# A change to a kernel

A Trainium2 kernel in raw Bass. Each change is traced through the code before it is run; then its result is given, and at the end why.

## The inputs

From the reference program:

~~~python
kernel_name = 'mk_macaron_d2_jaxref_r4_8089a6'
~~~

The reference program's inputs, by name, type and shape:

~~~text
L0_attn_x: float32 [4, 1024, 256]
L0_attn_wq: float32 [256, 256]
L0_attn_wk: float32 [256, 256]
L0_attn_wv: float32 [256, 256]
L0_attn_wgq: float32 [256, 128]
L0_attn_wgk: float32 [256, 128]
L0_attn_wgv: float32 [256, 128]
L0_attn_r_out_w: float32 [128, 256]
L0_attn_gate_local_w: float32 [16, 16]
L0_attn_gate_remote_w: float32 [16, 16]
L0_attn_w_out: float32 [256, 256]
L0_ffn_w1: float32 [1024, 256]
L0_ffn_b1: float32 [1024]
L0_ffn_w2: float32 [256, 1024]
L0_ffn_b2: float32 [256]
L1_attn_w_qkv: float32 [768, 256]
L1_attn_w_proj: float32 [256, 256]
L1_attn_b_proj: float32 [256]
L1_attn_rpe_q_table: float32 [16, 16, 63]
L1_attn_rpe_k_table: float32 [16, 16, 63]
L1_attn_rpe_v_table: float32 [16, 63, 16]
L1_ffn_weight: float32 [256, 256]
L1_ffn_ln_gamma: float32 [256]
L1_ffn_ln_beta: float32 [256]
~~~

## The kernel

This version passes the check below. Parts that the changes do not touch are left out, as marked.

~~~python
import numpy as np
import concourse.bass as bass
from concourse import mybir
from contextlib import ExitStack
F32 = mybir.dt.float32
F16 = mybir.dt.float16
ALU = mybir.AluOpType
ACT = mybir.ActivationFunctionType
AX = mybir.AxisListType
P = 128
B, S, D = 4, 1024, 256
NT = B * S // P
TPB = S // P
KD = D // P
HID = 1024
MH = HID // P
CT = 4
NC = NT // CT
CW = CT * P
ONE = 16
class Count:
    def __init__(self, sem, base=0, it=None, per=0):
        self.sem, self.k, self.it, self.per = sem, base, it, per
    def value(self):
        return ONE + self.k if self.it is None else ONE + self.it * self.per + self.k
def step(eng, ins, c):
    ins.then_inc(c.sem, 1)
    c.k += 1
    eng.wait_ge(c.sem, c.value())
def arm(sp, s):
    for x in s.values():
        sp.sem_inc(x, ONE)
def sems(nc, ctx, prefix, names):
    s = {n: nc.alloc_semaphore(f"{prefix}_{n}") for n in names.split()}
    def clear():
        with nc.Block() as block:
            @block.sync
            def _(sp):
                for x in s.values():
                    sp.sem_clear(x)
        for x in s.values():
            nc.release_semaphore(x)
    ctx.callback(clear)
    return s
STW = 1 + 4 * 6 + 4 * 2
def token_stats(nc, dve, rows, st, mv_out, n, c):
    sums = st[:, 1:25].rearrange("p (t s) -> p t s", t=4)
    agg = st[:, 25:33].rearrange("p (t s) -> p t s", t=4)
    for t in range(n):
        last = nc.vector.bn_stats(sums[:, t, :], rows[:, t, :])
    step(dve, last, c)
    nc.vector.memset(st[:, 0:1], 0.0)
    for t in range(n):
        last = nc.vector.bn_aggr(agg[:, t, :], sums[:, t, :])
    step(dve, last, c)
    step(dve, nc.vector.tensor_scalar(mv_out, agg[:, 0:n, :], 1.0, None, ALU.mult), c)
def prep_phase(nc, G, A):
    with ExitStack() as ctx:
        sb = lambda n, s, d=F32: ctx.enter_context(nc.sbuf_tensor(n, s, d))
# ... lines 60 to 68 left out
        pt = ctx.enter_context(nc.psum_tensor("pt0", [P, 4, 512], F32))
        pa = ctx.enter_context(nc.psum_tensor("pa0", [P, 512], F32))
# ... lines 71 to 73 left out
        def _(sp):
            arm(sp, s)
            sp.dma_start(G.x[:, :, :], A["x"].rearrange("b (t p) d -> p (b t) d", p=P)).then_inc(s["x_in"], 16)
            sp.dma_start(w1n[:, :, :], A["w1"].rearrange("(m p) d -> p m d", p=P)).then_inc(s["w1_in"], 16)
            sp.dma_start(w2n[:, :, :], A["w2"].rearrange("(k p) h -> p k h", p=P)).then_inc(s["w2_in"], 16)
            sp.dma_start(G.b1[:, :], A["b1"].rearrange("(m p) -> p m", p=P),
                         allow_slow_non_contiguous=True).then_inc(s["b_in"], 16)
            sp.dma_start(G.b2h[:, :], A["b2"].partition_broadcast(P)).then_inc(s["b_in"], 16)
            sp.wait_ge(s["b_in"], ONE + 32)
        @block.gpsimd
        def _(pool):
            nc.gpsimd.memset(G.ident[:, :], 0.0).then_inc(s["zero"], 1)
            nc.gpsimd.memset(G.ones[:, :], 1.0).then_inc(s["ones"], 1)
            pool.wait_ge(s["zero"], ONE + 1)
            nc.gpsimd.affine_select(out=G.ident[:, :], in_=G.ident[:, :], compare_op=ALU.not_equal, fill=1.0,
                                    base=0, pattern=[[-1, P]], channel_multiplier=1).then_inc(s["ident"], 1)
# ... lines 90 to 92 left out
            def do(ins):
                step(dve, ins, c)
            def sign(w, out, n):
                flat = pos[:, 0:n]
                do(nc.vector.tensor_scalar(flat, w, 0.0, None, ALU.is_lt))
                do(nc.vector.scalar_tensor_tensor(out, w, 0.0, flat, ALU.is_gt, ALU.subtract))
# ... lines 99 to 147 left out
def ffn_phase(nc, G, r):
    with ExitStack() as ctx:
        sb = lambda n, s, d=F32: ctx.enter_context(nc.sbuf_tensor(f"f{r}_{n}", s, d))
        ps = lambda n, s: ctx.enter_context(nc.psum_tensor(f"f{r}_{n}", s, F32))
# ... lines 152 to 167 left out
        OUT_PER = 7
        @block.sync
        def _(sp):
            arm(sp, s)
        @block.scalar
        def _(act):
            act.wait_ge(s["eps"], ONE + 1)
            nc.scalar.activation(sd[:, :], G.mv[:, :, 1], ACT.Sqrt, bias=eps[:, :]).then_inc(s["sd"], 1)
            with act.Fori(0, NC) as i:
                for k in range(KD):
                    act.wait_ge(s["xT"], ONE + i * KD + k + 1)
                    if k == 0:
                        act.wait_ge(s["H"], ONE + i * MH)
                    nc.scalar.activation(xhi[:, k, :], psT[:, k, :], ACT.Copy).then_inc(s["xhi"], 1)
                for m in range(MH):
                    act.wait_ge(s["H"], ONE + i * MH + m + 1)
# ... lines 184 to 188 left out
                    if m >= 2:
                        act.wait_ge(s["Y"], ONE + i * MH + m - 1)
                    nc.scalar.activation(hhi[:, m % 2, :], h[:, m % 2, :], ACT.Copy).then_inc(s["hhi"], 1)
        @block.vector
        def _(dve):
# ... lines 194 to 223 left out
            def hidden(i, m):
                if m < 2:
                    pe.wait_ge(s["h"], ONE + i * MH)
                else:
                    pe.wait_ge(s["h"], ONE + i * MH + m - 1)
                for k in range(KD):
                    for part, x in enumerate((xhi, xlo)):
                        last = nc.tensor.matmul(psH[:, m % 2, :], G.sw1T[:, k, m * P:m * P + P], x[:, k, :],
                                                start=(k + part == 0), stop=(k == KD - 1 and part == 1))
                last.then_inc(s["H"], 1)
            def down(i, m):
                pe.wait_ge(s["hlo"], ONE + i * MH + m + 1)
                for t in range(CT):
                    for part, x in enumerate((hhi, hlo)):
                        last = nc.tensor.matmul(psY[:, t, 0:D], x[:, m % 2, t * P:t * P + P], G.sw2T[:, m, :],
                                                start=(m + part == 0), stop=(m == MH - 1 and part == 1))
                last.then_inc(s["Y"], 1)
# ... lines 241 to 255 left out
NEG = -1e30
WIN = 64
NH, HD = 16, 16
HQ = NH // 4
LH, NL = 8, 64
CHUNK = S // NL
LW = 192
def rstd_phase(nc, G, name, eps_value):
    with ExitStack() as ctx:
        sd = ctx.enter_context(nc.sbuf_tensor(f"{name}_sd", [P, NT], F32))
        eps = ctx.enter_context(nc.sbuf_tensor(f"{name}_eps", [P, 1], F32))
# ... lines 267 to 269 left out
        def _(sp):
            arm(sp, s)
        @block.scalar
        def _(act):
            act.wait_ge(s["eps"], ONE + 1)
            nc.scalar.activation(sd[:, :], G.mv[:, :, 1], ACT.Sqrt, bias=eps[:, :]).then_inc(s["sd"], 1)
        @block.vector
        def _(dve):
            step(dve, nc.vector.memset(eps[:, :], eps_value), Count(s["eps"]))
            dve.wait_ge(s["sd"], ONE + 1)
            step(dve, nc.vector.reciprocal(G.rstd[:, :], sd[:, :]), Count(s["rstd"]))
def local_phase(nc, G, A):
    rstd_phase(nc, G, "a0n", 1e-5)
    with ExitStack() as ctx:
        sb = lambda n, s, d=F32: ctx.enter_context(nc.sbuf_tensor(f"a0_{n}", s, d))
        ps = lambda n, s: ctx.enter_context(nc.psum_tensor(f"a0_{n}", s, F32))
# ... lines 286 to 299 left out
        QT = sb("QT", [P, HQ, S])
        KT = sb("KT", [P, HQ, P + S])
        V = sb("V", [P, TPB, D])
        GQT = sb("GQT", [P, 2, S])
        GKT = sb("GKT", [P, 2, NL])
        GV = sb("GV", [P, LH // 2, 32])
# ... lines 306 to 312 left out
        PT = sb("PT", [P, 2, 1024])
# ... lines 314 to 323 left out
        R = ps("R", [P, 4, 512])
        Z = ps("Z", [P, 4, 512])
# ... lines 326 to 328 left out
        PROJ = ([("q", m, c) for c in range(2) for m in range(HQ)] + [("k", m, c) for c in range(2) for m in range(HQ)]
                + [("gq", m, c) for m in range(2) for c in range(2)] + [("v", t, 0) for t in range(0, TPB, 2)]
                + [("g", 0, 0), ("gate", 0, 0)])
        NPJ = len(PROJ)
        UNITS = [(t, hq) for t in range(TPB) for hq in range(HQ)]
        NU = len(UNITS)
        def pj_done(i, j):
            return i * ((NPJ + 1) // 2) + (j + 2) // 2, i * (NPJ // 2) + (j + 1) // 2
# ... lines 337 to 353 left out
        NWIN = 16 * (8 + 4 + 2 * NH)
# ... lines 355 to 393 left out
        def _(act):
            copy = lambda o_, i_: nc.scalar.activation(o_, i_, ACT.Copy)
            with act.Fori(0, B) as i:
# ... lines 397 to 403 left out
                for u in range(NU + 1):
# ... lines 405 to 414 left out
                    if u >= 1:
                        v = u - 1
                        act.wait_ge(s["T"], ONE + 2 * (i * NU + v) + 1)
                        if v >= 2:
                            act.wait_ge(s["O"], ONE + i * NU + v - 1)
                        copy(PT[:, v % 2, 0:512], Z[:, 0, :]).then_inc(s["PTa"], 1)
                for g in range(2):
                    if g == 0:
# ... lines 423 to 439 left out
        def _(dve):
            copy = lambda o_, i_: nc.vector.tensor_copy(o_, i_)
            def do(ins, name, value):
                ins.then_inc(s[name], 1)
                dve.wait_ge(s[name], ONE + value)
            dve.wait_ge(s["masks"], ONE + 1)
            with dve.Fori(0, B) as i:
# ... lines 447 to 461 left out
                for u in range(NU + 2):
# ... lines 463 to 473 left out
                    if 1 <= u <= NU:
                        v = u - 1
                        dve.wait_ge(s["T"], ONE + 2 * (i * NU + v) + 2)
                        if v >= 2:
                            dve.wait_ge(s["O"], ONE + i * NU + v - 1)
                        copy(PT[:, v % 2, 512:1024], Z[:, 1, :]).then_inc(s["PTd"], 1)
                    if u >= 2:
                        v = u - 2
# ... lines 482 to 536 left out
        def _(pe):
            pe.wait_ge(s["w_in"], ONE + NWIN)
            pe.wait_ge(s["masks"], ONE + 1)
            mm = nc.tensor.matmul
            with pe.Fori(0, B) as i:
                pe.wait_ge(s["xn"], ONE + i * TPB + TPB)
# ... lines 543 to 551 left out
                for j, (kind, m, c) in enumerate(PROJ):
# ... lines 553 to 556 left out
                    for k in range(KD):
                        fl = dict(start=k == 0, stop=k == KD - 1)
                        cols = slice(c * 512, c * 512 + 512)
                        if kind in ("q", "k", "gq"):
                            w = {"q": wq, "k": wk, "gq": wgq}[kind]
                            ins = mm(bank, w[:, k, 4 * m:4 * m + 4, :].rearrange("p h d -> p (h d)"), xT[:, k, cols], **fl)
                    if kind == "v":
                        for t in (m, m + 1):
                            for k in range(KD):
                                ins = mm(bank[:, (t - m) * D:(t - m) * D + D], xT[:, k, t * P:t * P + P], wv[:, k, :],
                                         start=k == 0, stop=k == KD - 1)
                    if kind == "g":
                        pe.wait_ge(s["pooled"], ONE + i * 3 + 3)
                        for mg in range(2):
                            for k in range(KD):
                                ins = mm(bank[:, mg * NL:mg * NL + NL],
                                         wgk[:, k, 4 * mg:4 * mg + 4, :].rearrange("p h d -> p (h d)"), xp[:, k, 0, :],
                                         start=k == 0, stop=k == KD - 1)
                        for k in range(KD):
                            ins = mm(bank[:, P:2 * P], xp[:, k, :, :].rearrange("p a n -> p (a n)"), wgv[:, k, :],
                                     start=k == 0, stop=k == KD - 1)
                    if kind == "gate":
                        for t in range(TPB):
                            for mq in range(HQ):
                                ins = mm(bank[:, t * 32:t * 32 + 32], QT[:, mq, t * P:t * P + P],
                                         gates[:, mq, :, :].rearrange("p a h -> p (a h)"),
                                         start=mq == 0, stop=mq == HQ - 1)
# ... lines 584 to 587 left out
                for u in range(NU + 2):
                    if u < NU:
# ... lines 590 to 592 left out
                        for c in range(4):
                            rows = slice(32 * c, 32 * c + HD)
                            ins = mm(R[:, c, 0:LW],
                                     QT[rows, hq, t * P:t * P + P], KT[rows, hq, t * P + WIN:t * P + WIN + LW],
                                     start=True, stop=True)
# ... lines 598 to 609 left out
                    if u >= 2:
# ... lines 611 to 616 left out
                        for c in range(4):
                            cols = slice((4 * hq + c) * HD, (4 * hq + c) * HD + HD)
                            if t > 0:
                                mm(Z[:, 2, c * HD:c * HD + HD], PT[:, v % 2, c * 256:c * 256 + P], V[:, t - 1, cols],
                                   start=True, stop=False)
                            ins = mm(Z[:, 2, c * HD:c * HD + HD], PT[:, v % 2, c * 256 + P:c * 256 + 256], V[:, t, cols],
                                     start=t == 0, stop=True)
                        ins.then_inc(s["O"], 1)
                pe.wait_ge(s["norm"], ONE + i * NU + NU)
                for g in range(2):
# ... lines 627 to 629 left out
                    for t in tiles:
# ... lines 631 to 633 left out
                        for h in range(LH):
                            rows = slice(32 * (h % 4), 32 * (h % 4) + HD)
                            at = (2 * q + h // 4) * NL
                            ins = mm(R[:, h % 4, at:at + NL], GQT[rows, h // 4, t * P:t * P + P],
                                     GKT[rows, h // 4, :], start=True, stop=True)
                        ins.then_inc(s["lS"], 1)
# ... lines 640 to 647 left out
                    for t in tiles:
# ... lines 649 to 651 left out
                        for a in range(LH // 2):
                            ins = mm(R[:, q, a * 32:a * 32 + 32], slT[:, q, a * P:a * P + P], GV[:, a, :],
                                     start=True, stop=True)
                        ins.then_inc(s["C"], 1)
# ... lines 656 to 659 left out
                    for t in tiles:
                        q, n = t % 4, i * TPB + t + 1
                        pe.wait_ge(s["Dev"], ONE + n)
                        mm(R[:, q, 0:D], remT[:, q, :], wr[:, :], start=True, stop=True).then_inc(s["E"], 1)
                    for t in tiles:
                        q, n = t % 4, i * TPB + t + 1
# ... lines 666 to 669 left out
                    for t in tiles:
                        q, n = t % 4, i * TPB + t + 1
                        pe.wait_ge(s["Fev"], ONE + n)
                        for k in range(KD):
                            ins = mm(R[:, q, 0:D], oT[:, q, k * P:k * P + P], wo[:, k, :],
                                     start=k == 0, stop=k == KD - 1)
                        ins.then_inc(s["out"], 1)
def bit_phase(nc, G, A, r, out=None):
    rstd_phase(nc, G, f"b{r}n", 1e-5)
    QB, CLIP = 128.0, float(np.float32(128.0 - 1e-5))
    with ExitStack() as ctx:
        sb = lambda n, sh, d=F32: ctx.enter_context(nc.sbuf_tensor(f"b{r}_{n}", sh, d))
        ps = lambda n, sh: ctx.enter_context(nc.psum_tensor(f"b{r}_{n}", sh, F32))
# ... lines 683 to 708 left out
        OUT_PER = 5
        @block.sync
        def _(sp):
            arm(sp, s)
            sp.dma_start(w[:, :, :], A["weight"].rearrange("(k p) d -> p k d", p=P)).then_inc(s["w_in"], 16)
            sp.dma_start(gm[:, :], A["gamma"].partition_broadcast(P)).then_inc(s["gb_in"], 16)
            sp.dma_start(bt[:, :], A["beta"].partition_broadcast(P)).then_inc(s["gb_in"], 16)
            sp.wait_ge(s["gb_in"], ONE + 32)
        @block.gpsimd
        def _(pool):
            pool.wait_ge(s["wsum"], ONE + 1)
            nc.gpsimd.partition_all_reduce(wall[:, :], wsum[:, :], P, bass.bass_isa.ReduceOp.add).then_inc(s["wall"], 1)
            pool.wait_ge(s["max1"], ONE + 1)
            nc.gpsimd.partition_all_reduce(gall[:, :], pmax[:, :], P, bass.bass_isa.ReduceOp.max).then_inc(s["gmax"], 1)
        @block.scalar
        def _(act):
            act.wait_ge(s["var"], ONE + 1)
            nc.scalar.activation(scl[:, :], tmp[:, :], ACT.Sqrt, bias=eps3[:, :]).then_inc(s["sd"], 1)
            with act.Fori(0, NC) as i:
                for k in range(KD):
                    act.wait_ge(s["xT"], ONE + i * KD + k + 1)
                    nc.scalar.activation(xhi[:, k, :], psT[:, k, :], ACT.Copy).then_inc(s["xhi"], 1)
        @block.vector
        def _(dve):
            c = Count(s["prep"])
            def do(ins):
                step(dve, ins, c)
# ... lines 736 to 752 left out
            with dve.Fori(0, NT) as t:
                cl = Count(s["prep"], base, t, 4)
                row = xn[:, t, :]
                step(dve, nc.vector.tensor_scalar(row, G.x[:, t, :], G.mv[:, t, 0:1], scl[:, bass.ds(t, 1)],
                                                  ALU.subtract, ALU.mult), cl)
                step(dve, nc.vector.tensor_tensor(row, row, gm[:, :], ALU.mult), cl)
                step(dve, nc.vector.tensor_tensor(row, row, bt[:, :], ALU.add), cl)
                step(dve, nc.vector.tensor_reduce(tmax[:, bass.ds(t, 1)], row, AX.X, ALU.max,
                                                  apply_absolute_value=True), cl)
            step(dve, nc.vector.tensor_reduce(pmax[:, :], tmax[:, :], AX.X, ALU.max), Count(s["max1"]))
# ... lines 763 to 768 left out
            with dve.Fori(0, NC) as i:
                cl = Count(s["xq"], 0, i, 2)
                dve.wait_ge(s["xT"], ONE + i * KD)
                step(dve, nc.vector.tensor_scalar(xq[:, :, :], xn[:, bass.ds(i * CT, CT), :], gi[:, :], CLIP,
                                                  ALU.mult, ALU.min), cl)
                step(dve, nc.vector.tensor_scalar(xq[:, :, :], xq[:, :, :], -CLIP, None, ALU.max), cl)
# ... lines 775 to 779 left out
                co = Count(s["out"], 0, i, OUT_PER)
                rows = G.x[:, bass.ds(i * CT, CT), :]
                step(dve, nc.vector.scalar_tensor_tensor(y[:, :, :], psY[:, :, 0:D], osc[:, :], rows, ALU.mult, ALU.add), co)
                step(dve, nc.vector.tensor_scalar(rows, y[:, :, :], 1.0, None, ALU.mult), co)
                token_stats(nc, dve, y, st, G.mv[:, bass.ds(i * CT, CT), :], CT, co)
                assert co.k == OUT_PER
        @block.tensor
# ... lines 787 to 803 left out
NM = 63
HALF = NM // 2
BW = 96
GW = 192
KPAD = B * S + 64
YW = 128
KQ = 70
PADW = 32 + S + 32
VW = HD + 1
LT, LV = 2, 3
def rel_phase(nc, G, A):
    rstd_phase(nc, G, "a1n", 1e-5)
    with ExitStack() as ctx:
        sb = lambda n, sh, d=F32: ctx.enter_context(nc.sbuf_tensor(f"a1_{n}", sh, d))
        V = sb("V", [P, NT, NH, VW])
# ... lines 819 to 822 left out
        QKD = nc.dram_tensor("a1_qk", [4, D, B * S], F16, kind="Internal").ap()
        END = nc.dram_tensor("a1_ends", [2, 2, 32, B * S], F16, kind="Internal").ap()
        GD = nc.dram_tensor("a1_bias", [B * S, NH, BW], F32, kind="Internal").ap()
        PW = nc.dram_tensor("a1_band", [B * S, NH, GW], F32, kind="Internal").ap()
        with ExitStack() as parts:
            psb = lambda n, sh, d=F32: parts.enter_context(nc.sbuf_tensor(f"a1_{n}", sh, d))
            QH = psb("QH", [P, KD, B * S], F16)
            QL = psb("QL", [P, KD, B * S], F16)
            KH = psb("KH", [P, KD, KPAD], F16)
            KL = psb("KL", [P, KD, KPAD], F16)
# ... lines 833 to 836 left out
def rel_project(nc, G, A, V, wpT, BDv, rvd, rv62, QH, QL, KH, KL, tabs, QKD, END):
    with ExitStack() as ctx:
        sb = lambda n, sh, d=F32: ctx.enter_context(nc.sbuf_tensor(f"a1p_{n}", sh, d))
        ps = lambda n, sh: ctx.enter_context(nc.psum_tensor(f"a1p_{n}", sh, F32))
# ... lines 841 to 859 left out
        def _(sp):
# ... lines 861 to 877 left out
            with sp.Fori(0, B) as b:
                for half in range(2):
                    sp.wait_ge(s["Elo"], ONE + b * 4 + half * 2 + 2)
                    for n in range(2):
                        sp.dma_start(END[n, :, :, bass.ds(b * S + half * CW, CW)].rearrange("l e t -> e l t"),
                                     ehl[:, n, :, :]).then_inc(s["e_out"], 16)
            sp.wait_ge(s["Qlo"], ONE + 4 * NC)
# ... lines 885 to 907 left out
        def _(act):
            with act.Fori(0, B) as b:
                for half in range(2):
                    n = b * 2 + half
                    for k in range(KD):
                        act.wait_ge(s["xT"], ONE + n * KD + k + 1)
                        nc.scalar.activation(xT[:, k, :], psT[:, k, :], ACT.Copy).then_inc(s["xTev"], 1)
                    for m in range(4):
                        act.wait_ge(s["Q"], ONE + n * 4 + m + 1)
                        act.wait_ge(s["E"], ONE + n * 2)
                        nc.scalar.activation(qf[:, m, :], psQ[:, m, :], ACT.Copy,
                                             scale=0.25 if m < 2 else 1.0).then_inc(s["Qf"], 1)
                    for t in range(CT):
                        act.wait_ge(s["V"], ONE + n * CT + t + 1)
                        nc.scalar.activation(V[:, n * CT + t, :, 0:HD],
                                             psQ[:, t, 0:D].rearrange("p (h d) -> p h d", h=NH),
                                             ACT.Copy).then_inc(s["Vev"], 1)
        @block.vector
        def _(dve):
            c = Count(s["tab"])
            def do(ins):
                step(dve, ins, c)
# ... lines 930 to 957 left out
            with dve.Fori(0, B) as b:
                for half in range(2):
                    n = b * 2 + half
                    dve.wait_ge(s["xT"], ONE + n * KD)
                    for t in range(CT):
                        nc.vector.tensor_scalar(xn[:, t, :], G.x[:, n * CT + t, :], G.mv[:, n * CT + t, 0:1],
                                                G.rstd[:, bass.ds(n * CT + t, 1)], ALU.subtract,
                                                ALU.mult).then_inc(s["xn"], 1)
                    for m in range(4):
                        dve.wait_ge(s["Qf"], ONE + n * 4 + m + 1)
                        if m < 2:
                            hi, lo = (a[:, m, bass.ds(n * CW, CW)] for a in (QH, QL))
                        else:
                            hi, lo = (a[:, m - 2, bass.ds(n * CW + 32, CW)] for a in (KH, KL))
                        ins = nc.vector.tensor_scalar(hi, qf[:, m, :], 1.0, None, ALU.mult)
                        ins.then_inc(s["Qhi"], 1)
# ... lines 974 to 983 left out
        def _(pe):
            mm = nc.tensor.matmul
            pe.wait_ge(s["w_in"], ONE + 32)
            for g in range(4):
# ... lines 988 to 994 left out
            with pe.Fori(0, B) as b:
                for half in range(2):
# ... lines 997 to 1005 left out
                    for m in range(4):
                        for k in range(KD):
                            ins = mm(psQ[:, m, :], wT[:, k, m * P:m * P + P], xT[:, k, :], start=k == 0, stop=k == KD - 1)
                        ins.then_inc(s["Q"], 1)
                    for t in range(CT):
                        pe.wait_ge(s["Qf"], ONE + n * 4 + t + 1)
                        for k in range(KD):
                            ins = mm(psQ[:, t, 0:D], xT[:, k, t * P:t * P + P], wT[:, k, 2 * D:3 * D],
                                     start=k == 0, stop=k == KD - 1)
                        ins.then_inc(s["V"], 1)
                    pe.wait_ge(s["Elo"], ONE + n * 2)
                    for m in range(2):
                        for k in range(KD):
                            ins = mm(psE[0:32, m, :], BDu[:, m, k, :, :].rearrange("p e h -> p (e h)"), qf[:, 2 * m + k, :],
                                     start=k == 0, stop=k == KD - 1)
                        ins.then_inc(s["E"], 1)
def rel_bias(nc, QH, QL, KH, KL, tabs, GD):
    with ExitStack() as ctx:
        Gt = ctx.enter_context(nc.sbuf_tensor("a1b_G", [P, 2, 32, 2, BW], F32))
        pq = ctx.enter_context(nc.psum_tensor("a1b_q", [P, 4, 512], F32))
        pk = ctx.enter_context(nc.psum_tensor("a1b_k", [P, 4, 512], F32))
        s = sems(nc, ctx, "a1b", "q qev k kev out0 out1")
        block = ctx.enter_context(nc.Block())
        TQH, TQL, TKH, TKL = tabs
        QB_, KB_ = 16, 12
        @block.sync
        def _(sp):
            arm(sp, s)
            with sp.Fori(0, KD) as m:
                for pair in range(4):
                    sp.wait_ge(s["kev"], ONE + (m * 4 + pair + 1) * KB_)
                    sp.dma_start(GD[:, bass.ds(8 * m + 2 * pair, 2), :].rearrange("(p r) h x -> p r (h x)", r=32),
                                 Gt[:, pair % 2, :, :, :].rearrange("p r h x -> p r (h x)")).then_inc(s[f"out{pair % 2}"], 16)
            for n in range(2):
                sp.wait_ge(s[f"out{n}"], ONE + 16 * 4)
        @block.scalar
        def _(act):
            with act.Fori(0, KD) as m:
                for pair in range(4):
                    n = m * 4 + pair
                    for r in range(QB_):
                        act.wait_ge(s[f"out{pair % 2}"], ONE + 16 * (m * 2 + pair // 2))
                        act.wait_ge(s["q"], ONE + n * QB_ + r + 1)
                        nc.scalar.activation(Gt[:, pair % 2, 2 * r:2 * r + 2, :, :].rearrange("p r h x -> p (r h x)"),
                                             pq[:, r % 4, 0:4 * BW], ACT.Copy).then_inc(s["qev"], 1)
        @block.vector
        def _(dve):
            with dve.Fori(0, KD) as m:
                for pair in range(4):
                    n = m * 4 + pair
                    for x in range(KB_):
                        dve.wait_ge(s["k"], ONE + n * KB_ + x + 1)
                        dve.wait_ge(s["qev"], ONE + (n + 1) * QB_)
                        for h in range(2):
                            g = Gt[:, pair % 2, :, h, 8 * x:8 * x + 8]
                            ins = nc.vector.tensor_tensor(
                                g, pk[:, x % 4, :].rearrange("p (x h r) -> p h r x", x=8, h=2)[:, h, :, :], g, ALU.add)
                        ins.then_inc(s["kev"], 1)
        @block.tensor
        def _(pe):
            mm = nc.tensor.matmul
            with pe.Fori(0, KD) as m:
                for pair in range(4):
                    n = m * 4 + pair
                    hs = slice(2 * pair, 2 * pair + 2)
                    for r in range(QB_):
# ... lines 1072 to 1075 left out
                        for e in range(2):
                            tok = 2 * r + e
                            for p, (a, w) in enumerate(((QH, TQH), (QL, TQH), (QH, TQL))):
                                ins = mm(pq[:, r % 4, 2 * BW * e:2 * BW * e + 2 * BW],
                                         a[:, bass.ds(m, 1), tok:tok + 32 * (P - 1) + 1:32].rearrange("p k t -> p (k t)"),
                                         w[:, bass.ds(m, 1), hs, 31 - tok:31 - tok + BW].rearrange("p k h x -> p (k h) x"),
                                         start=p == 0, stop=p == 2)
                        ins.then_inc(s["q"], 1)
                    for x in range(KB_):
# ... lines 1085 to 1088 left out
                        for e in range(8):
                            key = 8 * x + e
                            for p, (a, w) in enumerate(((KH, TKH), (KL, TKH), (KH, TKL))):
                                ins = mm(pk[:, x % 4, 64 * e:64 * e + 64],
                                         a[:, bass.ds(m, 1), key:key + 32 * (P - 1) + 1:32].rearrange("p k t -> p (k t)"),
                                         w[:, bass.ds(m, 1), hs, BW - 1 - key:BW - 1 - key + 32].rearrange("p k h x -> p (k h) x"),
                                         start=p == 0, stop=p == 2)
                        ins.then_inc(s["k"], 1)
def skewed(PW, I):
    pitch = NH * GW
    return bass.AP(PW.tensor, I * P * pitch + 1, [[S * pitch, B], [pitch + 1, P], [GW, NH], [1, 64]])
def rel_attend(nc, G, A, V, wpT, BDv, rvd, rv62, QKD, END, GD, PW):
    with ExitStack() as ctx:
        sb = lambda n, sh, d=F32: ctx.enter_context(nc.sbuf_tensor(f"a1c_{n}", sh, d))
        ps = lambda n, sh: ctx.enter_context(nc.psum_tensor(f"a1c_{n}", sh, F32))
# ... lines 1104 to 1109 left out
        lowf = sb("lowf", [P, P])
        Vs = sb("Vs", [P, 2, 2, TPB, VW])
        spare = sb("spare", [P, 1])
        nb = sb("nb", [P, 2])
        Pb = sb("Pb", [P, 4, PADW])
        PT = sb("PT", [P, 2, TPB, P])
# ... lines 1116 to 1118 left out
        RS = sb("RS", [P, TPB, NH])
        SD = sb("SD", [P, TPB, NH])
        XOT = sb("XOT", [P, TPB, NH // 2, P])
        Dt = sb("Dt", [P, TPB, NH, 64])
        DT = sb("DT", [P, NH // 2, P])
# ... lines 1124 to 1130 left out
        SP = ps("S", [P, 2, S])
        DG = ps("DG", [P, 512])
        TP = ps("T", [P, 2, 512])
        OP = ps("O", [P, 512])
        s = sems(nc, ctx, "a1c", "const qin0 qin1 gin0 gin1 bp_in S sel bias shift exp pw0 pw1 pw2 pw3 T Tev O Oev diag coll vals "
                 "din Dtr Dev Otr Dm comb Xtr Xev proj fin xz pools")
        block = ctx.enter_context(nc.Block())
        NS = 2 * TPB
        FIN = 11
        QIN, GIN = 16 * 16, 16 * 4
        TPT = NH // 2
        @block.sync
        def _(sp):
# ... lines 1144 to 1146 left out
            with sp.Fori(0, B) as b:
                with sp.Fori(0, TPT) as hp:
                    turn = b * TPT + hp
                    for hh in range(2):
                        h, toks = hp * 2 + hh, bass.ds(b * S, S)
                        rows = bass.ds(h * HD, HD)
                        inc = s[f"qin{hh}"]
                        sp.wait_ge(s["S"], ONE + turn * NS - TPB * (1 - hh))
                        for d in range(2):
                            for p in range(2):
                                at = 32 * d + 16 * p
                                sp.dma_start(Qs[at:at + HD, hh, :], QKD[p, rows, toks]).then_inc(inc, 16)
                                for K in (KLt, KRt):
                                    sp.dma_start(K[at:at + HD, hh, :], QKD[2 + d, rows, toks]).then_inc(inc, 16)
                        for e, K in enumerate((KLt, KRt)):
                            end = bass.ds(h + NH * e, 1)
                            sp.dma_start(Qs[64 + 2 * e:66 + 2 * e, hh, :],
                                         END[0, :, end, toks].rearrange("l e t -> (l e) t")).then_inc(inc, 16)
                            sp.dma_start(K[68:70, hh, :],
                                         END[1, :, end, toks].rearrange("l e t -> (l e) t")).then_inc(inc, 16)
                        sp.wait_ge(s["bias"], ONE + turn * NS - TPB * (1 - hh))
                        for g in range(4):
                            src = GD[toks, bass.ds(h, 1), :].rearrange("(i g r) h x -> g r i (h x)", g=4, r=32)
                            sp.dma_start(Gw[32 * g:32 * g + 32, hh, :, 32 * g:32 * g + BW],
                                         src[g]).then_inc(s[f"gin{hh}"], 16)
            sp.wait_ge(s["bp_in"], ONE + 16)
        @block.gpsimd
        def _(pool):
# ... lines 1175 to 1179 left out
            nc.gpsimd.memset(Gw[:, :, :, :], 0.0)
            nc.gpsimd.memset(XOT[:, :, :, :], 0.0)
            nc.gpsimd.memset(Vs[:, :, :, :, :], 0.0)
            step(pool, nc.gpsimd.memset(upf[:, :], 1.0), c)
            step(pool, nc.gpsimd.affine_select(out=KLt[:, :, :], in_=KLt[:, :, :], compare_op=ALU.is_ge, fill=0.0,
                                               base=65, pattern=[[0, 2], [0, S]], channel_multiplier=-1), c)
            step(pool, nc.gpsimd.affine_select(out=KRt[:, :, :], in_=KRt[:, :, :], compare_op=ALU.is_ge, fill=0.0,
                                               base=-66, pattern=[[0, 2], [0, S]], channel_multiplier=1), c)
            nc.gpsimd.affine_select(out=upf[:, :], in_=upf[:, :], compare_op=ALU.is_gt, fill=0.0, base=0,
                                    pattern=[[1, P]], channel_multiplier=-1).then_inc(s["const"], 1)
        FIRST, REST = range(LV), range(LV, NS + LV)
        @block.scalar
        def _(act):
            def steps(b, hp, ks, more):
                T = b * TPT + hp
                for k in ks:
                    if k >= LT and (k - LT < NS or more):
                        v = T * NS + k - LT
                        for half in range(2):
                            act.wait_ge(s["T"], ONE + 2 * v + half + 1)
                            if half == 0:
                                act.wait_ge(s["O"], ONE + v - 1)
                            nc.scalar.activation(PT[:, (k - LT) % 2, 4 * half:4 * half + 4, :].rearrange("p j q -> p (j q)"),
                                                 TP[:, half, :], ACT.Copy).then_inc(s["Tev"], 1)
                    if k < NS or more:
                        n = T * NS + k
                        act.wait_ge(s["shift"], ONE + n + 1)
                        act.wait_ge(s["T"], ONE + (n - 3) * 2)
                        act.wait_ge(s["diag"], ONE + n - 3)
                        act.wait_ge(s[f"pw{k % 4}"], ONE + 16 * (T * 4 + k // 4))
                        if k % TPB == 0:
                            act.wait_ge(s["coll"], ONE + 2 * T + k // TPB - 1)
                        nc.scalar.activation(Pb[:, k % 4, 32:32 + S], SP[:, k % 2, :], ACT.Exp,
                                             bias=nb[:, k % 2:k % 2 + 1],
                                             accum_out=rsl[:, k % NS:k % NS + 1]).then_inc(s["exp"], 1)
                    if k < NS or more:
                        act.wait_ge(s["exp"], ONE + n + 1)
                        I = k % TPB
                        act.dma_start(PW[bass.ds(b * S + I * P, P), bass.ds(hp * 2 + k // TPB, 1), :],
                                      Pb[:, k % 4, I * P:I * P + GW].unsqueeze(1)).then_inc(s[f"pw{k % 4}"], 16)
                    if k >= LV:
                        v = T * NS + k - LV
                        hh, I = (k - LV) // TPB, (k - LV) % TPB
                        act.wait_ge(s["O"], ONE + v + 1)
                        nc.scalar.activation(XOT[64 * hh:64 * hh + VW, I, bass.ds(hp, 1), :].rearrange("p a q -> p (a q)"),
                                             OP[64 * hh:64 * hh + VW, 0:P], ACT.Copy).then_inc(s["Oev"], 1)
            with act.Fori(0, B) as b:
                steps(b, 0, FIRST, True)
                with act.Fori(0, TPT - 1) as hp:
                    steps(b, hp, REST, True)
                steps(b, TPT - 1, REST, False)
                for q in range(4):
                    act.wait_ge(s[f"pw{q}"], ONE + 16 * 4 * TPT * (b + 1))
                for I in range(TPB):
                    act.dma_start(Dt[:, I, :, :], skewed(PW, I)[bass.ds(b, 1)].rearrange(
                        "b p h m -> (b p) h m")).then_inc(s["din"], 16)
                for I in range(TPB):
                    m = b * TPB + I
                    for half in range(2):
                        act.wait_ge(s["Dtr"], ONE + 2 * m + half + 1)
                        if half == 0:
                            act.wait_ge(s["Dm"], ONE + m)
                        nc.scalar.activation(DT[:, 4 * half:4 * half + 4, :].rearrange("p j q -> p (j q)"), TP[:, half, :],
                                             ACT.Copy).then_inc(s["Dev"], 1)
                    act.wait_ge(s["Xtr"], ONE + m + 1)
                    nc.scalar.activation(xoT[:, :], DG[:, 0:D], ACT.Copy).then_inc(s["Xev"], 1)
        @block.vector
        def _(dve):
            def do(ins, name, value):
                ins.then_inc(s[name], 1)
                dve.wait_ge(s[name], ONE + value)
            def steps(b, hp, ks, more):
                T = b * TPT + hp
                for k in ks:
                    if k < NS or more:
                        hh, I = k // TPB % 2, k % TPB
                        n = T * NS + k
                        p2 = k % 2
                        if I == 0:
                            dve.wait_ge(s[f"gin{hh}"], ONE + GIN * (T + k // NS + 1))
                        dve.wait_ge(s["S"], ONE + n + 1)
                        nc.vector.memset(spare[:, :], 0.0)
                        do(nc.vector.copy_predicated(SP[:, p2, I * P:I * P + P], upper[:, :], DG[:, 0:P]), "sel", n + 1)
                        w0, w1 = (32 if I == 0 else 0), (160 if I == TPB - 1 else GW)
                        band = SP[:, p2, I * P - 32 + w0:I * P - 32 + w1]
                        do(nc.vector.tensor_tensor(band, band, Gw[:, hh, I, w0:w1], ALU.add), "bias", n + 1)
                        dve.wait_ge(s["exp"], ONE + n - 1)
                        nc.vector.tensor_reduce(nb[:, p2:p2 + 1], SP[:, p2, :], AX.X, ALU.max,
                                                negate=True).then_inc(s["shift"], 1)
                    if k >= LT and (k - LT < NS or more):
                        v = T * NS + k - LT
                        I = (k - LT) % TPB
                        dve.wait_ge(s["exp"], ONE + v + 1)
                        dve.wait_ge(s["diag"], ONE + v)
                        nc.vector.tensor_tensor_reduce(out=junk[:, :], in0=Pb[:, (k - LT) % 4, 32 + I * P:32 + I * P + P],
                                                       in1=lowf[:, :], scale=1.0, scalar=0.0, op0=ALU.mult, op1=ALU.add,
                                                       accum_out=sdl[:, (k - LT) % NS:(k - LT) % NS + 1]
                                                       ).then_inc(s["diag"], 1)
                        if I == 0:
                            head, hh = T * 2 + (k - LT) // TPB, (k - LT) // TPB % 2
                            hv = hp * 2 + (k - LT) // TPB
                            dve.wait_ge(s["O"], ONE + v - TPB)
                            for one in range(2):
                                w = VW if one else HD
                                ins = nc.vector.tensor_scalar(Vs[:, hh, one, :, 0:w].unsqueeze(2),
                                                              V[:, bass.ds(b * TPB, TPB), bass.ds(hv, 1), 0:w], 1.0, None,
                                                              ALU.mult)
                            ins.then_inc(s["vals"], 1)
                        if I == TPB - 1:
                            head, hh = T * 2 + (k - LT) // TPB, (k - LT) // TPB
                            dve.wait_ge(s["diag"], ONE + v + 1)
                            for src, dst in ((rsl, RS), (sdl, SD)):
                                ins = nc.vector.tensor_scalar(dst[:, :, bass.ds(hp * 2 + hh, 1)],
                                                              src[:, hh * TPB:hh * TPB + TPB].unsqueeze(2), 1.0, None,
                                                              ALU.mult)
                            do(ins, "coll", head + 1)
            dve.wait_ge(s["const"], ONE + 1)
            nc.vector.tensor_copy(upper[:, :], upf[:, :])
            do(nc.vector.tensor_scalar(lowf[:, :], upf[:, :], -1.0, 1.0, ALU.mult, ALU.add), "xz", 1)
            with dve.Fori(0, B) as b:
                steps(b, 0, FIRST, True)
                with dve.Fori(0, TPT - 1) as hp:
                    steps(b, hp, REST, True)
                steps(b, TPT - 1, REST, False)
                for I in range(TPB):
                    m = b * TPB + I
                    cf = Count(s["fin"], I * FIN, b, TPB * FIN)
                    bc = lambda a: a.unsqueeze(2).to_broadcast([P, NH, HD])
                    f = lambda ins: step(dve, ins, cf)
                    sums = SP[:, I % 2, :].rearrange("p (h c) -> p h c", h=NH)
                    f(nc.vector.reciprocal(RS[:, I, :], RS[:, I, :]))
                    dve.wait_ge(s["Otr"], ONE + m + 1)
                    f(nc.vector.tensor_tensor(s0[:, :], sums[:, :, HD], SD[:, I, :], ALU.add))
                    f(nc.vector.tensor_tensor(t2[:, :, :], rvd[:, :, :], bc(s0[:, :]), ALU.mult))
                    f(nc.vector.tensor_tensor(t2[:, :, :], t2[:, :, :], sums[:, :, 0:HD], ALU.add))
                    dve.wait_ge(s["Dm"], ONE + m + 1)
                    f(nc.vector.tensor_tensor(t1[:, :, :], OP[:, 0:D].rearrange("p (h d) -> p h d", h=NH), t2[:, :, :], ALU.add))
                    f(nc.vector.tensor_tensor(t1[:, :, :], t1[:, :, :], bc(RS[:, I, :]), ALU.mult))
                    do(nc.vector.tensor_tensor(t1[:, :, :], t1[:, :, :], rv62[:, :, :], ALU.add), "comb", m + 1)
                    dve.wait_ge(s["proj"], ONE + m + 1)
                    f(nc.vector.tensor_tensor(row[:, 0, :], DG[:, D:2 * D], bp[:, :], ALU.add))
                    xrow = G.x[:, m, :]
                    f(nc.vector.tensor_tensor(row[:, 0, :], row[:, 0, :], xrow, ALU.add))
                    do(nc.vector.tensor_scalar(xrow, row[:, 0, :], 1.0, None, ALU.mult), "xz", 1 + m + 1)
                    token_stats(nc, dve, row, st, G.mv[:, bass.ds(m, 1), :], 1, cf)
                    assert cf.k == (I + 1) * FIN, cf.k
        @block.tensor
        def _(pe):
            mm = nc.tensor.matmul
            def steps(b, hp, ks, more):
                T = b * TPT + hp
                for k in ks:
                    if k < NS or more:
                        hh, I = k // TPB % 2, k % TPB
                        n = T * NS + k
                        if I == 0:
                            pe.wait_ge(s[f"qin{hh}"], ONE + QIN * (T + k // NS + 1))
                        pe.wait_ge(s["exp"], ONE + n - 1)
                        pe.wait_ge(s["sel"], ONE + n)
                        if ks is FIRST and k == 0:
                            pe.wait_ge(s["fin"], ONE + b * TPB * FIN)
                        q = Qs[:, hh, I * P:I * P + P]
                        edge = (I + 1) * P
                        cuts = [(KLt, 0, min(edge, 512)), (KLt, 512, edge), (KRt, edge, 512), (KRt, max(edge, 512), S)]
                        for K, lo, hi in cuts:
                            if lo < hi:
                                mm(SP[:, k % 2, lo:hi], q, K[:, hh, lo:hi], start=True, stop=True)
                        mm(DG[:, 0:P], q, KRt[:, hh, I * P:I * P + P], start=True, stop=True).then_inc(s["S"], 1)
                    if k >= LT and (k - LT < NS or more):
                        v = T * NS + k - LT
                        pe.wait_ge(s["exp"], ONE + v + 1)
                        for half in range(2):
                            pe.wait_ge(s["Tev"], ONE + 2 * v - 1 + half)
                            for q in range(4):
                                J = 4 * half + q
                                ins = nc.tensor.transpose(TP[:, half, q * P:q * P + P],
                                                          Pb[:, (k - LT) % 4, 32 + J * P:32 + J * P + P], G.ident[:, :])
                            ins.then_inc(s["T"], 1)
                    if k >= LV:
                        v = T * NS + k - LV
                        hh, I = (k - LV) // TPB, (k - LV) % TPB
                        pe.wait_ge(s["Tev"], ONE + 2 * v + 2)
                        pe.wait_ge(s["Oev"], ONE + v)
                        if I == 0:
                            pe.wait_ge(s["vals"], ONE + T * 2 + hh + 1)
                        for J in range(TPB):
                            ins = mm(OP[64 * hh:64 * hh + VW, 0:P], Vs[:, hh, int(J < I), J, :], PT[:, (k - LV) % 2, J, :],
                                     start=J == 0, stop=J == TPB - 1)
                        ins.then_inc(s["O"], 1)
            pe.wait_ge(s["const"], ONE + 1)
            with pe.Fori(0, B) as b:
                steps(b, 0, FIRST, True)
                with pe.Fori(0, TPT - 1) as hp:
                    steps(b, hp, REST, True)
                steps(b, TPT - 1, REST, False)
                pe.wait_ge(s["Oev"], ONE + (b + 1) * TPT * NS)
                pe.wait_ge(s["exp"], ONE + (b + 1) * TPT * NS)
                for I in range(TPB):
                    m = b * TPB + I
                    pe.wait_ge(s["fin"], ONE + (m - 1) * FIN)
                    for pair in range(NH // 2):
                        ins = nc.tensor.transpose(SP[:, I % 2, pair * P:pair * P + P], XOT[:, I, pair, :], G.ident[:, :])
                    ins.then_inc(s["Otr"], 1)
                    if I == 0:
                        pe.wait_ge(s["din"], ONE + 16 * TPB * (b + 1))
                    for half in range(2):
                        pe.wait_ge(s["Dev"], ONE + 2 * m - 1 + half)
                        for q in range(4):
                            pair = 4 * half + q
                            ins = nc.tensor.transpose(TP[:, half, q * P:q * P + P],
                                                      Dt[:, I, 2 * pair:2 * pair + 2, :].rearrange("p h m -> p (h m)"),
                                                      G.ident[:, :])
                        ins.then_inc(s["Dtr"], 1)
                    pe.wait_ge(s["Dev"], ONE + 2 * m + 2)
                    pe.wait_ge(s["comb"], ONE + m)
                    for pair in range(NH // 2):
                        ins = mm(OP[:, 32 * pair:32 * pair + 32], DT[:, pair, :], BDv[:, pair, :], start=True, stop=True)
                    ins.then_inc(s["Dm"], 1)
                    pe.wait_ge(s["comb"], ONE + m + 1)
                    pe.wait_ge(s["fin"], ONE + m * FIN)
                    x_out = t1[:, :, :].rearrange("p h d -> p (h d)")
                    for q in range(KD):
                        ins = nc.tensor.transpose(DG[:, q * P:q * P + P], x_out[:, q * P:q * P + P], G.ident[:, :])
                    ins.then_inc(s["Xtr"], 1)
                    pe.wait_ge(s["Xev"], ONE + m + 1)
                    for q in range(KD):
                        ins = mm(DG[:, D:2 * D], xoT[:, q * P:q * P + P], wpT[:, q, :], start=q == 0, stop=q == KD - 1)
                    ins.then_inc(s["proj"], 1)
class Globals:
    pass
def macaron_kernel(nc, A, out):
    with ExitStack() as ctx:
        sb = lambda n, s, d=F32: ctx.enter_context(nc.sbuf_tensor(n, s, d))
        G = Globals()
# ... lines 1414 to 1417 left out
        with ExitStack() as early:
            sb = lambda n, s, d=F32: early.enter_context(nc.sbuf_tensor(n, s, d))
# ... lines 1420 to 1431 left out
        s_out = ctx.enter_context(nc.semaphore("stored"))
        block = ctx.enter_context(nc.Block())
        @block.sync
        def _(sp):
            sp.dma_start(out.rearrange("b (t p) d -> p (b t) d", p=P), G.x[:, :, :]).then_inc(s_out, 16)
            sp.wait_ge(s_out, 16)
STOP = 99
PHASES = [lambda nc, G, A: ffn_phase(nc, G, 0), local_phase, lambda nc, G, A: ffn_phase(nc, G, 1),
          lambda nc, G, A: bit_phase(nc, G, A, 0),
          rel_phase, lambda nc, G, A: bit_phase(nc, G, A, 1)]
_INS = {'x': 'L0_attn_x', 'wq': 'L0_attn_wq', 'wk': 'L0_attn_wk', 'wv': 'L0_attn_wv', 'wgq': 'L0_attn_wgq',
# ... lines 1443 to 1447 left out
def kernel(**inputs):
# ... lines 1449 to 1454 left out
    for short, name in _INS.items():
        a = _np.ascontiguousarray(inputs[name])
        arrays[f"in_{name}_dram"] = a
        aps[short] = nc.dram_tensor(f"in_{name}_dram", a.shape, _mybir.dt.from_np(a.dtype), kind="ExternalInput").ap()
    out = nc.dram_tensor("out_0_dram", (4, 1024, 256), _mybir.dt.float32, kind="ExternalOutput").ap()
# ... lines 1460 to 1464 left out
~~~

## The check

Each version is built for the chip and then run in the instruction-level simulator with its race detector on. The run must end, and the outputs must be finite and agree with the reference within bounds. A version can fail by a data race, a semaphore race, a deadlock, NaN or inf, wrong values, a read of memory that it has not written, or a refusal by the build. The simulator fills memory that was never written with NaN and refuses most reads of bytes that still belong to an earlier tile.

## Change 1, to the kernel above

~~~diff
--- before.py
+++ after.py
@@ -1220,9 +1220,10 @@
                     if k >= LV:
                         v = T * NS + k - LV
                         hh, I = (k - LV) // TPB, (k - LV) % TPB
+                        at = 64 * hh + 32 * (I % 2)
                         act.wait_ge(s["O"], ONE + v + 1)
-                        nc.scalar.activation(XOT[64 * hh:64 * hh + VW, I, bass.ds(hp, 1), :].rearrange("p a q -> p (a q)"),
-                                             OP[64 * hh:64 * hh + VW, 0:P], ACT.Copy).then_inc(s["Oev"], 1)
+                        nc.scalar.activation(XOT[at:at + VW, I, bass.ds(hp, 1), :].rearrange("p a q -> p (a q)"),
+                                             OP[at:at + VW, 0:P], ACT.Copy).then_inc(s["Oev"], 1)
             with act.Fori(0, B) as b:
                 steps(b, 0, FIRST, True)
                 with act.Fori(0, TPT - 1) as hp:
@@ -1306,7 +1307,7 @@
                     cf = Count(s["fin"], I * FIN, b, TPB * FIN)
                     bc = lambda a: a.unsqueeze(2).to_broadcast([P, NH, HD])
                     f = lambda ins: step(dve, ins, cf)
-                    sums = SP[:, I % 2, :].rearrange("p (h c) -> p h c", h=NH)
+                    sums = SP[:, I % 2, :].rearrange("p (h c) -> p h c", h=NH)[:, :, 32 * (I % 2):32 * (I % 2) + VW]
                     f(nc.vector.reciprocal(RS[:, I, :], RS[:, I, :]))
                     dve.wait_ge(s["Otr"], ONE + m + 1)
                     f(nc.vector.tensor_tensor(s0[:, :], sums[:, :, HD], SD[:, I, :], ALU.add))
@@ -1358,12 +1359,13 @@
                     if k >= LV:
                         v = T * NS + k - LV
                         hh, I = (k - LV) // TPB, (k - LV) % TPB
+                        at = 64 * hh + 32 * (I % 2)
                         pe.wait_ge(s["Tev"], ONE + 2 * v + 2)
-                        pe.wait_ge(s["Oev"], ONE + v)
+                        pe.wait_ge(s["Oev"], ONE + v - 1)
                         if I == 0:
                             pe.wait_ge(s["vals"], ONE + T * 2 + hh + 1)
                         for J in range(TPB):
-                            ins = mm(OP[64 * hh:64 * hh + VW, 0:P], Vs[:, hh, int(J < I), J, :], PT[:, (k - LV) % 2, J, :],
+                            ins = mm(OP[at:at + VW, 0:P], Vs[:, hh, int(J < I), J, :], PT[:, (k - LV) % 2, J, :],
                                      start=J == 0, stop=J == TPB - 1)
                         ins.then_inc(s["O"], 1)
             pe.wait_ge(s["const"], ONE + 1)
~~~

### Trace

1. Hunks in order.
   - ACT: the source `OP` and target `XOT` rows move from `64 * hh` to `at = 64 * hh + 32 * (I % 2)`, 17 rows (`VW`). `O` and `Oev` counts are unchanged.
   - DVE: `sums`, a view of `SP[:, I % 2, :]`, is cut to columns `32 * (I % 2)` onward, 17 wide.
   - PE: matmul output goes to `OP[at:at + VW, 0:P]`, and the wait on `Oev` drops from `ONE + v` to `ONE + v - 1`.

2. Are the rows legal? `hh` is 0 or 1 and `I` runs 0 to 7, so `at` is 0, 32, 64 or 96, and the ranges are 0–16, 32–48, 64–80 and 96–112. Each stays in one quadrant. The Trainium skill's TensorE page allows column tiles starting at 0, 32, 64 and 96 when the output starts there. The moving operand has 128 columns, so an output row is 512 bytes in one bank. ACT reads and writes at the same start partition. Both operands are legal.

3. Do PE and ACT agree on `at`? Both derive `hh` and `I` from `k - LV` with the same `k`, and `v = T * NS + k - LV` matches. At k=3: v=0, hh=0, I=0, at=0. At k=4: at=32. At k=10: I=7, at=32. At k=11: hh=1, I=0, at=64. At k=18: I=7, at=96. ACT waits `O >= ONE + v + 1`, so it reads finished sums.

4. Does the relaxed wait let PE overwrite rows that ACT is still reading? `Oev >= ONE + v - 1` means copies 0 to v-2 are done, while copy v-1 may be in flight. Within a head, v-1 has the other parity, hence another quadrant; at v=1 PE writes 32–48 while ACT reads 0–16. At v=8 (at=64) the neighbour v=7 is at 32. At v=16, the next pair, at=0 and v=15 is at 96. The previous use of any quadrant is at least two turns back: v=2 reuses v=0, and the wait needs `Oev` 17, so copy 0 is done. Byte ranges never overlap unordered.

5. Same bank, though: is that a collision? All four ranges sit in the one bank of `OP`, and PE's write of v can overlap ACT's read of v-1. The Trainium skill's PSUM page says two engines on one bank collide per 32-partition quadrant, and that different quadrants ran clean. Adjacent turns always differ in quadrant, as step 4 lists. Does `start=J == 0` harm the neighbour? The same page has that clearing bits only, in the quadrants written; group v-1 has also ended in PE order.

6. Did the old wait protect anything else? `PT` reuse is held by `act.wait_ge(s["O"], ONE + v - 1)` on ACT, `TP` by `Tev`, `SP` by `exp` and `sel`, and `Vs` by `vals` against `O >= v - TPB`. For PE's read of `PT`, `Tev >= ONE + 2 * v + 2` remains. None of these needs the removed count.

7. First trip and ends. At v=0 the wait is 15, which `arm` meets at 16; PE has already passed `const`. Could a lower threshold deadlock? It only admits PE earlier. After the heads, PE waits `Oev >= ONE + (b + 1) * TPT * NS`, so all copies land before transposes read `XOT` and before `Dm` matmuls write `OP[:, 0:256]`. The next batch writes `OP` after PE's own `comb >= ONE + m + 1` wait, which covers DVE's read of `OP`.

8. Does the combine read the moved columns? The transpose of `XOT[:, I, pair, :]` puts partition p in column `pair * 128 + p`. With 64 columns per head, head 2*pair+hh has its sums at `32 * (I % 2)` to +16. For I=0 the view is 0–16; for I=1 it is 32–48; for I=7 it is 32–48. `sums[:, :, HD]` is index 16 of 17, the last, so in bounds. `0:HD` gives the values. Parity uses the same tile index `I` in all three places.

9. Are unused `XOT` rows clean? `memset(XOT[:, :, :, :], 0.0)` fills them all before `const`. Each `I` always uses the same rows, so no stale row appears in a later batch. ACT's overwrite in the next batch follows its wait on `Xtr`, which PE raises after that tile's transposes; matmuls complete in program order.

10. No fault was found. The riskiest new access is PE's write of turn v beside ACT's read of turn v-1 in one bank; `at = 64 * hh + 32 * (I % 2)` puts them in different quadrants, and `Oev >= ONE + v - 1` closes reuse. The remaining doubt is a checker that judges by whole bank. The forecast is a pass.

Verdict before the run: it passes the check (chance of passing: 84 in 100).

### Result

The version passed the check.

## Why change 1 passed

A near version failed with a data race:

~~~text
PsumBankConflict: PSUM bank conflict (core 0): Activation READ(a1c_O) and the earlier PE WRITE(a1c_O) both use PSUM bank 7, partitions 0-31, and nothing orders them: the earlier instruction is PE instruction #8901 and engine Activation is only synchronized with PE instructions through #8881.
Prior Instruction I-48466 :  PE Matmult out=[dt.float32@a1c_O_set+128:[[512, 17], [1, 128]]] in=[dt.float32@a1c_PT_set+1920:[[2048, 128], [1, 128]], dt.float32@a1c_Vs_set+119:[[544, 128], [1, 17]]] start_tensor_calc=False stop_tensor_calc=True tile_size=(128, 32) tile_position=(0, 0)  update:S[a1c_O]++1
[cut]
~~~

From that version to this one:

~~~diff
--- before.py
+++ after.py
@@ -1221,7 +1221,8 @@
                         v = T * NS + k - LV
                         hh, I = (k - LV) // TPB, (k - LV) % TPB
+                        at = 64 * hh + 32 * (I % 2)
                         act.wait_ge(s["O"], ONE + v + 1)
-                        nc.scalar.activation(XOT[64 * hh:64 * hh + VW, I, bass.ds(hp, 1), :].rearrange("p a q -> p (a q)"),
-                                             OP[64 * hh:64 * hh + VW, (k - LV) % 2 * P:(k - LV) % 2 * P + P], ACT.Copy).then_inc(s["Oev"], 1)
+                        nc.scalar.activation(XOT[at:at + VW, I, bass.ds(hp, 1), :].rearrange("p a q -> p (a q)"),
+                                             OP[at:at + VW, 0:P], ACT.Copy).then_inc(s["Oev"], 1)
             with act.Fori(0, B) as b:
                 steps(b, 0, FIRST, True)
@@ -1307,5 +1308,5 @@
                     bc = lambda a: a.unsqueeze(2).to_broadcast([P, NH, HD])
                     f = lambda ins: step(dve, ins, cf)
-                    sums = SP[:, I % 2, :].rearrange("p (h c) -> p h c", h=NH)
+                    sums = SP[:, I % 2, :].rearrange("p (h c) -> p h c", h=NH)[:, :, 32 * (I % 2):32 * (I % 2) + VW]
                     f(nc.vector.reciprocal(RS[:, I, :], RS[:, I, :]))
                     dve.wait_ge(s["Otr"], ONE + m + 1)
@@ -1359,4 +1360,5 @@
                         v = T * NS + k - LV
                         hh, I = (k - LV) // TPB, (k - LV) % TPB
+                        at = 64 * hh + 32 * (I % 2)
                         pe.wait_ge(s["Tev"], ONE + 2 * v + 2)
                         pe.wait_ge(s["Oev"], ONE + v - 1)
@@ -1364,5 +1366,5 @@
                             pe.wait_ge(s["vals"], ONE + T * 2 + hh + 1)
                         for J in range(TPB):
-                            ins = mm(OP[64 * hh:64 * hh + VW, (k - LV) % 2 * P:(k - LV) % 2 * P + P], Vs[:, hh, int(J < I), J, :], PT[:, (k - LV) % 2, J, :],
+                            ins = mm(OP[at:at + VW, 0:P], Vs[:, hh, int(J < I), J, :], PT[:, (k - LV) % 2, J, :],
                                      start=J == 0, stop=J == TPB - 1)
                         ins.then_inc(s["O"], 1)
~~~

PE may now run one turn ahead of ACT's copy-out: `pe.wait_ge(s["Oev"], ONE + v - 1)` leaves copy v-1 possibly unfinished while turn v writes `OP`. `OP` is one 2 KiB bank, so everything depends on which partitions the two accesses use. `at = 64 * hh + 32 * (I % 2)` starts consecutive turns at 0 and 32 for `hh` 0, 64 and 96 for `hh` 1, and 0 again after 96. Adjacent turns never share a 32-partition quadrant, and a reused quadrant is covered by the count of v-1 copies.

The near version has the same relaxed wait, but separates turns by columns, `(k - LV) % 2 * P`, with rows still at `64 * hh`. Its message shows PE writing from element 128, 17 rows, against an ACT read, both on "PSUM bank 7, partitions 0-31". `Vs` offset 119 is 7 * 17, so this is the last J, and output element 128 makes the turn an odd one. The read is likely the preceding even turn's: #8881 is 20 instructions earlier, the size of a turn with three score pieces.

The deciding rule, in the Trainium skill's PSUM page and in the message's wording, counts bank and quadrant, not columns. `sums` with offset `32 * (I % 2)` keeps the values right.

On a chip. No chip run of this version is shown, and a pass in the simulator leaves that open.

The trace in hindsight. The forecast was right. Step 5 decided it, resting on step 4's list of quadrants. 

Recounted: k=3, 4, 10, 11 and 18 give `at` 0, 32, 32, 64 and 96; v=0 waits for 15; v=2 waits for 17, so copy 0 is done; 1024 columns over 16 heads are 64 per head, and `HD` is index 16, the last, of the 17-wide view.

The pass, with the near message's "partitions 0-31", settles step 10's doubt about a checker that judges by whole bank.

Step 9's claim that the `XOT` fill lands before `const` leans partly on Pool lines left out; the change does not touch that order.

To carry over. When a wait is relaxed so that a TensorE write may overlap another engine's read of the same PSUM bank, check that the concurrent turns use different 32-partition quadrants; disjoint columns are not enough. Then check that reuse of each quadrant is still counted and that later readers follow the moved rows.
